# A change to a kernel

A Trainium2 kernel in raw Bass. Each change is traced through the code before it is run; then its result is given, and at the end why.

## The inputs

From the reference program:

~~~python
kernel_name = 'mk_seq_postln_d2_jaxref_r4_1926a8'
~~~

The reference program's inputs, by name, type and shape:

~~~text
L0_attn_x: float32 [4, 1024, 256]
L0_attn_conv_weight: float32 [256, 1, 4]
L0_attn_conv_bias: float32 [256]
L0_attn_Wr_w: float32 [256, 256]
L0_attn_Wr_b: float32 [256]
L0_attn_Wi_w: float32 [256, 256]
L0_attn_Wi_b: float32 [256]
L0_attn_log_a: float32 [256]
L0_attn_out_w: float32 [256, 256]
L0_attn_norm_w: float32 [256]
L0_ffn_W1: float32 [256, 1024]
L0_ffn_b1: float32 [1024]
L0_ffn_W2: float32 [1024, 256]
L0_ffn_b2: float32 [256]
L1_attn_in_proj_w: float32 [512, 256]
L1_attn_conv_w: float32 [256, 1, 4]
L1_attn_conv_b: float32 [256]
L1_attn_x_proj_w: float32 [33, 256]
L1_attn_dt_proj_w: float32 [256, 1]
L1_attn_dt_proj_b: float32 [256]
L1_attn_A_log: float32 [256, 16]
L1_attn_out_proj_w: float32 [256, 256]
L1_ffn_w1: float32 [256, 1024]
L1_ffn_b1: float32 [1024]
L1_ffn_w2: float32 [1024, 256]
L1_ffn_b2: float32 [256]
~~~

## The kernel

This version passes the check below. Parts that the changes do not touch are left out, as marked.

~~~python
from contextlib import ExitStack
from dataclasses import dataclass
from itertools import accumulate
import concourse.bass as bass
from concourse import mybir
from concourse.alu_op_type import AluOpType as ALU
ACT = mybir.ActivationFunctionType
F32 = mybir.dt.float32
F32R = mybir.dt.float32r
P = 128
D = 256
H = D // P
L = 1024
NSEQ = 4
T = 512
# ... lines 16 to 20 left out
FF = 1024
FB = FF // P
# ... lines 23 to 34 left out
CONV_W, CONV_B, WR_B, WI_B, LOG_A = 0, 4, 5, 6, 7
MCONV_W, MCONV_B, DT_W, DT_B, A_LOG = 8, 12, 13, 14, 15
# ... lines 37 to 43 stand in the diff
    i: int
    seq: int
# ... lines 46 to 69 left out
CHUNKS = cut()
NCHUNK = len(CHUNKS)
BLOCKS = [0, *accumulate(ch.nb for ch in CHUNKS)]
PAIRS = [0, *accumulate(ch.nj for ch in CHUNKS)]
SAVED = [0, *accumulate(0 if ch.closes else NS for ch in CHUNKS)]
def build(nc, xT, x, par, ffb, rows, gateT, outT, inT, xpT, opT, w1a, w2a, w1b, w2b, out):
    ctx = ExitStack()
    with ctx:
        def sb(name, shape, dt=F32):
            return ctx.enter_context(nc.sbuf_tensor(name, shape, dt))
        def bank(name):
            return ctx.enter_context(nc.psum_tensor(name, [P, T], F32))
        def sem(name):
            return ctx.enter_context(nc.semaphore(name))
# ... lines 84 to 90 left out
        half_bias = sb("half_bias", [P, H, 2])
# ... lines 92 to 96 left out
        gate_w = sb("gate_w", [P, H, 2 * D])
# ... lines 98 to 105 left out
        conv = sb("conv", [P, H, T])
        tg = sb("tg", [P, 2 * H, T])
# ... lines 108 to 138 left out
        row_st6 = sb("row_st6", [P, FB, 6])
        row_mv = sb("row_mv", [P, FB, 2])
# ... lines 141 to 145 left out
        pA = [bank("pA0"), bank("pA1")]
        pC = [bank("pC0"), bank("pC1")]
        pS = ctx.enter_context(nc.psum_tensor("pS", [P, 2, H, T], F32))
        def inputs(n):
            return pS[:, n % 2, :, :]
        def C_bank(n):
# ... lines 152 to 157 stand in the diff
            ln_om sq_ready d_ready g_ready b_ready h_scan out_mm sq_sum ms_ready rms_ready o_scaled o_weighed
            x1T_mm x1T_ready x1b_ready up0_mm relu0 down0_mm
            x2T_mm x2T_ready x_mm z_mm hist_ready xi_ready mconv_first mtap_ready mconv_sum tz_ready zz_ready tcv_ready v_ready
# ... lines 161 to 163 left out
        S = {n: sem(n) for n in names}
        weight_loaded = {n: sem(f"{n}_loaded") for n in "gate xp out w1_0 w2_0 in op w1_1 w2_1".split()}
        xt_loaded = [sem(f"xt_loaded{n}") for n in range(2)]
        sum_ready, ms_row, ve_ready, rstd_ready, norm_ready = (
            [sem(f"{k}{n}") for n in range(4)] for k in ("sum_ready", "ms_row", "ve", "rstd_ready", "norm"))
        LN_GATE, LN_PREP, LN_Y, LN_OUT = range(4)
# ... lines 170 to 183 left out
        def conv_done(eng, ch):
            if ch.i < EARLY:
                eng.wait_ge(S["conv_early"], H * PAD * (ch.i + 1))
            else:
                eng.wait_ge(S["conv_sum"], PAD * (ch.i + 1 - EARLY))
        @block.sync
        def _(sp):
# ... lines 191 to 193 left out
            def load(ch):
                if ch.i >= 2:
                    if ch.i - 2 < EARLY:
                        sp.wait_ge(S["conv_early"], H * PAD * (ch.i - 1))
                    else:
                        sp.wait_ge(S["tap_ready"], H * PAD * (ch.i - 1 - EARLY))
                sp.dma_start(xt[ch.side][:, :, 0:PAD + ch.T], xT[:, :, ch.seq, ch.t0:ch.t0 + PAD + ch.T]).then_inc(xt_loaded[ch.side], 16)
            def load_rows(ch):
                if ch.i > 0:
                    sp.wait_ge(sum_ready[LN_GATE], ch.i)
                g = ch.t0 // P
                sp.dma_start(xtok[:, 0:ch.nb, :], x_blocks[:, ch.seq, g:g + ch.nb, :]).then_inc(S["xtok_loaded"], 16)
            def store(ch):
                sp.wait_ge(norm_ready[LN_OUT], BLOCKS[ch.i + 1])
                g = ch.t0 // P
                sp.dma_start(out_blocks[:, ch.seq, g:g + ch.nb, :], x3b[:, 0:ch.nb, :]).then_inc(S["stored"], 16)
            def load_weights():
                def weight(n, dst, src):
                    sp.dma_start(dst, src.rearrange("(h k) n -> k h n", k=P)).then_inc(weight_loaded[n], 16)
                weight("gate", gate_w[:], gateT)
                sp.dma_start(ffb_sb[:], ffb[:]).then_inc(S["small_loaded"], 16)
                sp.dma_start(rows_sb[:], rows.rearrange("(o a) d -> o a d", o=1).to_broadcast([P, 3, D])).then_inc(S["small_loaded"], 16)
# ... lines 216 to 237 left out
        def _(pool):
# ... lines 239 to 249 left out
            def gate_scales(ch):
                c, nb, n = ch.i, ch.nb, LN_GATE
                pool.wait_ge(S["meanvar"], BLOCKS[c + 1])
                nc.gpsimd.tensor_tensor(ve[n][:, 0:nb], mv[:, 0:nb, 1], eps_rows[:, 0, 0:nb], ALU.add).then_inc(ve_ready[n], 1)
                nc.gpsimd.tensor_scalar(neg_mean[:, 0:nb], mv[:, 0:nb, 0], -1.0, None, ALU.mult).then_inc(S["neg_ready"], 1)
                pool.wait_ge(ve_ready[n], c + 1)
                nc.gpsimd.tensor_tensor(rstd[n][:, 0:nb], ve[n][:, 0:nb], minus_half[:, 0:nb], ALU.pow).then_inc(rstd_ready[n], 1)
                pool.wait_ge(S["neg_ready"], c + 1)
                pool.wait_ge(rstd_ready[n], c + 1)
                nc.gpsimd.tensor_tensor(shift[:, 0:nb], neg_mean[:, 0:nb], rstd[n][:, 0:nb], ALU.mult).then_inc(S["shift_ready"], 1)
            def row_scales(n, ch):
                c, nb = ch.i, ch.nb
                pool.wait_ge(ms_row[n], BLOCKS[c + 1])
# ... lines 263 to 265 left out
            def add_bias(n, layer, src, dst, done, ch):
                if ch.i == 0:
                    pool.wait_ge(S["b2_centred"], 2)
                pool.wait_ge(norm_ready[n], BLOCKS[ch.i + 1])
# ... lines 270 to 273 left out
            def conv_add(ch, k):
# ... lines 275 to 277 left out
                if k == 1:
                    pool.wait_ge(S["conv_first"], H * (ch.i + 1))
# ... lines 280 to 282 left out
                nc.gpsimd.tensor_tensor(conv[:, :, 0:ch.T], conv[:, :, 0:ch.T], tap[:, :, 0:ch.T], ALU.add).then_inc(S["conv_sum"], 1)
# ... lines 284 to 291 left out
            def inv_rms(ch):
                c, nb = ch.i, ch.nb
                pool.wait_ge(S["sq_sum"], BLOCKS[c + 1])
                nc.gpsimd.tensor_tensor(ms[:, 0:nb], ssq[:, 0:nb], eps_rows[:, 1, 0:nb], ALU.add).then_inc(S["ms_ready"], 1)
                pool.wait_ge(S["ms_ready"], c + 1)
                nc.gpsimd.tensor_tensor(rms[:, 0:nb], ms[:, 0:nb], minus_half[:, 0:nb], ALU.pow).then_inc(S["rms_ready"], 1)
            def rms_residual(ch):
                c = ch.i
                pool.wait_ge(S["o_scaled"], BLOCKS[c + 1])
# ... lines 301 to 306 left out
                nc.gpsimd.tensor_tensor(x1[:, 0:ch.nb, :], x1[:, 0:ch.nb, :], xtok[:, 0:ch.nb, :], ALU.add).then_inc(sum_ready[LN_GATE], 1)
# ... lines 308 to 316 left out
            def decay_steps(ch):
                c = ch.i
                pool.wait_ge(S["la_scan"], 2 * c + 2)
                nc.gpsimd.tensor_tensor(decay[:, :, 0:ch.T], st[:, 0:H, 1:1 + ch.T], st[:, 0:H, 0:ch.T], ALU.subtract).then_inc(S["dl_ready"], 1)
            def readout(ch, gate):
                if gate is not None:
                    conv_done(pool, gate)
# ... lines 324 to 330 left out
            def opening(ahead, gate, prep, scan, tail):
                if gate is not None:
                    decay_steps(gate)
# ... lines 334 to 365 stand in the diff
                save_carry(scan, 5)
                mconv_add(prep, 2)
                sum_states(scan, 6)
# ... lines 369 to 383 stand in the diff
                save_carry(scan, 12)
                sum_states(scan, 10)
                sum_states(scan, 11)
# ... lines 387 to 397 stand in the diff
                save_carry(scan, 1)
                readout(tail, gate)
                row_scales(LN_PREP, prep)
                sum_states(scan, 1)
# ... lines 402 to 408 stand in the diff
                save_carry(scan, 4)
                mconv_add(prep, 1)
# ... lines 411 to 417 left out
                inv_rms(gate)
                rms_residual(gate)
                save_carry(scan, 8)
                gate_scales(gate)
# ... lines 422 to 600 left out
        def _(act):
# ... lines 602 to 604 left out
            nc.scalar.mul(half_bias[:], par_sb[:, :, WR_B:WI_B + 1], 0.5).then_inc(S["hb_ready"], 1)
# ... lines 606 to 609 left out
            nc.scalar.activation(ls[:, 2, :], ls[:, 1, :], ACT.Ln, bias=1.0).then_inc(S["la_ln"], 1)
            act.wait_ge(S["hb_ready"], 1)
            def conv_first(ch):
                c = ch.i
                act.wait_ge(xt_loaded[ch.side], 16 * (c // 2 + 1))
                if ch.i > 0:
                    act.wait_ge(S["sq_sum"], BLOCKS[c])
                for h in range(H):
                    nc.scalar.activation(conv[:, h, 0:ch.T], xt[ch.side][:, h, 0:ch.T], ACT.Identity, bias=par_col(h, CONV_B),
                                         scale=par_col(h, CONV_W)).then_inc(S["conv_first"], 1)
            def conv_tap(ch, k, prep):
                if ch.i < EARLY:
                    return
                if k > 1:
                    act.wait_ge(S["conv_sum"], PAD * (ch.i - EARLY) + k - 1)
                elif prep is not None:
# ... lines 626 to 629 left out
            def gate_tanh(ch, w, h):
                c = ch.i
                j = H * w + h
# ... lines 633 to 639 stand in the diff
                    act.wait_ge(S["s_ready"], 2)
                act.wait_ge(S["gate_tanh"], 4 * ch.i + 2)
                for h in range(H):
                    nc.scalar.activation(decay[:, h, 0:ch.T], tg[:, h, 0:ch.T], ACT.Identity, bias=s4[:, h:h + 1],
                                         scale=s4[:, h:h + 1]).then_inc(S["lraw"], 1)
            def a_squared(ch):
                c = ch.i
                if ch.i == 0:
                    act.wait_ge(S["s_ready"], 2)
                act.wait_ge(S["gate_tanh"], 4 * c + 2)
                for h in range(H):
                    nc.scalar.activation(inj[:, h, 0:ch.T], tg[:, h, 0:ch.T], ACT.Exp, bias=s8[:, h:h + 1],
                                         scale=s8[:, h:h + 1]).then_inc(S["a2_ready"], 1)
            def decays(ch):
                act.wait_ge(S["dl_ready"], ch.i + 1)
                nc.scalar.activation(decay[:, :, 0:ch.T], decay[:, :, 0:ch.T], ACT.Exp).then_inc(S["d_ready"], 1)
            def root_ln(ch):
                act.wait_ge(S["om_clipped"], ch.i + 1)
                nc.scalar.activation(inj[:, :, 0:ch.T], inj[:, :, 0:ch.T], ACT.Ln, scale=-1.0).then_inc(S["ln_om"], 1)
            def root_exp(ch):
                act.wait_ge(S["ln_om"], ch.i + 1)
                nc.scalar.activation(inj[:, :, 0:ch.T], inj[:, :, 0:ch.T], ACT.Exp, scale=0.5).then_inc(S["sq_ready"], 1)
            def squares(ch):
                for b in range(ch.nb):
                    act.wait_ge(S["out_mm"], PAIRS[ch.i] + b // 2 + 1)
                    nc.scalar.activation(sq[:, b, :], pC[b // 2][:, b % 2 * D:b % 2 * D + D], ACT.Square, scale=D ** -0.5,
                                         accum_out=ssq[:, b:b + 1]).then_inc(S["sq_sum"], 1)
            def over_rms(ch):
                act.wait_ge(S["rms_ready"], ch.i + 1)
                for b in range(ch.nb):
                    nc.scalar.activation(x1[:, b, :], pC[b // 2][:, b % 2 * D:b % 2 * D + D], ACT.Copy,
                                         scale=rms[:, b:b + 1]).then_inc(S["o_scaled"], 1)
# ... lines 672 to 677 left out
            def row_squares(n, ch, rows, unused):
                if n == LN_Y and ch.i > 0:
                    act.wait_ge(S["stored"], 16 * ch.i)
                for b in range(ch.nb):
                    act.wait_ge(sum_ready[n], PAIRS[ch.i] + b // 2 + 1)
# ... lines 683 to 697 left out
            def relu(layer, ch, f, before=None):
                mm, done = ((S["up0_mm"], S["relu0"]), (S["up1_mm"], S["relu1"]))[layer]
                if f == 0 and before is not None:
                    act.wait_ge((S["down1_mm"], S["down0_mm"])[layer], PAIRS[before.i + 1])
                if ch.i == 0 and layer == 0 and f == 0:
                    act.wait_ge(S["small_loaded"], 32)
                act.wait_ge(mm, FB * ch.i + f + 1)
                nc.scalar.activation(hT[:, f, 0:ch.T], pA[f % 2][:, 0:ch.T], ACT.Relu,
                                     bias=ffb_sb[:, layer, f:f + 1]).then_inc(done, 1)
            def mconv_input(ch, h):
# ... lines 708 to 711 left out
                nc.scalar.copy(xi[:, h, PAD:PAD + ch.T], pA[h][:, 0:ch.T]).then_inc(S["xi_ready"], 1)
            def mconv_first(ch, tail):
                if tail is not None:
                    act.wait_ge(S["op_mm"], PAIRS[tail.i + 1])
# ... lines 716 to 719 left out
            def mconv_tap(ch, k):
                c = ch.i
                if k > 1:
                    act.wait_ge(S["mconv_sum"], PAD * (ch.i - MEARLY) + k - 1)
# ... lines 724 to 728 left out
            def z_tanh(ch, h):
                act.wait_ge(S["z_mm"], H * ch.i + h + 1)
                nc.scalar.activation(zz[ch.side][:, h, 0:ch.T], pC[h][:, 0:ch.T], ACT.Tanh, scale=0.5).then_inc(S["tz_ready"], 1)
            def mconv_tanh(ch):
                if ch.i < MEARLY:
                    act.wait_ge(S["mconv_early"], H * PAD * (ch.i + 1))
                else:
                    act.wait_ge(S["mconv_sum"], PAD * (ch.i + 1 - MEARLY))
                nc.scalar.activation(v[:, :, 0:ch.T], cv[:, :, 0:ch.T], ACT.Tanh, scale=0.5).then_inc(S["tcv_ready"], 1)
            def x_proj_high(ch):
                act.wait_ge(S["xp_mm"], ch.i + 1)
                nc.scalar.mul(stack[ch.side][0:NXK, 0:ch.T], pA[0][0:NXK, 0:ch.T], 0.5).then_inc(S["stack_hi"], 1)
# ... lines 741 to 761 left out
            def opening(ahead, gate, prep, scan, tail):
                if gate is not None:
                    gate_tanh(gate, 0, 0)
                    gate_tanh(gate, 0, 1)
                    log_decay(gate)
                    gate_tanh(gate, 1, 0)
                    a_squared(gate)
                    gate_tanh(gate, 1, 1)
                    decays(gate)
# ... lines 771 to 826 stand in the diff
                relu(0, gate, 2)
                relu(0, gate, 3)
                relu(0, gate, 4)
                relu(0, gate, 5)
# ... lines 831 to 854 stand in the diff
                mconv_tap(prep, 1)
                z_tanh(prep, 0)
                z_tanh(prep, 1)
                mconv_tap(prep, 2)
# ... lines 859 to 871 stand in the diff
                state_decay(scan, 11)
# ... lines 873 to 883 stand in the diff
                relu(0, gate, 4)
# ... lines 885 to 917 stand in the diff
                mconv_tap(prep, 1)
# ... lines 919 to 928 left out
                squares(gate)
# ... lines 930 to 1174 left out
        def _(dve):
# ... lines 1176 to 1201 left out
            def row_stats(ch):
                dve.wait_ge(sum_ready[LN_GATE], ch.i + 1)
                for b in range(ch.nb):
                    V.bn_stats(st6[:, b, :], x1[:, b, :]).then_inc(S["stats"], 1)
            def row_moments(ch):
                dve.wait_ge(S["stats"], BLOCKS[ch.i + 1])
                for b in range(ch.nb):
                    V.bn_aggr(mv[:, b, :], st6[:, b, :]).then_inc(S["meanvar"], 1)
# ... lines 1210 to 1226 left out
            def centre_op(ch):
                if ch.i == 0:
                    dve.wait_ge(S["w2_centred"], FB)
                    centre(weight_loaded["op"], 16, lambda k: op_w[:, k, :], H, 2 + FB, S["op_centred"], 0.5)
            def centre_w2_1(ch):
                if ch.i == 0:
                    dve.wait_ge(S["op_centred"], H)
                    centre(weight_loaded["w2_1"], 16, lambda k: w2[1][:, k, :], FB, 2 + FB + H, S["w2_centred"])
                    dve.wait_ge(S["w2_centred"], 2 * FB)
            def residual(n, ch, j, mm, bank_, res, y):
                dve.wait_ge(mm, PAIRS[ch.i] + j + 1)
                rows_ = ch.pair(j)
                nb = rows_.stop - rows_.start
                V.tensor_tensor(y[:, rows_, :], bank_[:, 0:nb * D].rearrange("p (b d) -> p b d", b=nb),
                                res[:, rows_, :], ALU.add).then_inc(sum_ready[n], 1)
            def conv_early(ch):
                if ch.i >= EARLY:
                    return
                dve.wait_ge(S["conv_first"], H * (ch.i + 1))
                for k in range(1, TAPS):
                    for h in range(H):
                        if k > 1:
                            dve.wait_ge(S["conv_early"], H * (PAD * ch.i + k - 2) + h + 1)
                        V.scalar_tensor_tensor(out=conv[:, h, 0:ch.T], in0=xt[ch.side][:, h, k:k + ch.T], scalar=par_col(h, CONV_W + k),
                                               in1=conv[:, h, 0:ch.T], op0=ALU.mult, op1=ALU.add).then_inc(S["conv_early"], 1)
# ... lines 1252 to 1259 left out
            def clip_log_decay(ch):
                if ch.opens:
                    V.memset(st[:, :, 0:1], 0.0).then_inc(S["seeded"], 1)
                else:
                    end = CHUNKS[ch.i - 1].T
                    V.tensor_copy(st[:, :, 0:1], st[:, :, end:end + 1]).then_inc(S["seeded"], 1)
                dve.wait_ge(S["lraw"], H * (ch.i + 1))
                V.tensor_scalar(decay[:, :, 0:ch.T], decay[:, :, 0:ch.T], CLIP_A_LOG, None, ALU.max).then_inc(S["l_clipped"], 1)
            def log_A(ch):
                c = ch.i
                dve.wait_ge(S["seeded"], c + 1)
                dve.wait_ge(S["l_clipped"], c + 1)
                for h in range(H):
                    V.tensor_tensor_scan(st[:, h, 1:1 + ch.T], decay[:, h, 0:ch.T], clip[:].to_broadcast([P, ch.T]), st[:, h, 0:1],
                                         ALU.add, ALU.max).then_inc(S["la_scan"], 1)
            def a2_minus_1(ch):
                c = ch.i
                dve.wait_ge(S["a2_ready"], 2 * c + 2)
                V.tensor_scalar(inj[:, :, 0:ch.T], inj[:, :, 0:ch.T], 1.0, -1e-6, ALU.subtract, ALU.min).then_inc(S["om_clipped"], 1)
            def gate_input(ch):
                c = ch.i
                dve.wait_ge(S["gate_tanh"], 4 * c + 4)
                V.scalar_tensor_tensor(out=tg[:, H:, 0:ch.T], in0=tg[:, H:, 0:ch.T], scalar=1.0, in1=conv[:, :, 0:ch.T],
                                       op0=ALU.add, op1=ALU.mult).then_inc(S["g_ready"], 1)
            def scaled_input(ch):
                c = ch.i
                dve.wait_ge(S["g_ready"], c + 1)
                dve.wait_ge(S["sq_ready"], c + 1)
                V.scalar_tensor_tensor(out=tg[:, H:, 0:ch.T], in0=tg[:, H:, 0:ch.T], scalar=0.5, in1=inj[:, :, 0:ch.T],
                                       op0=ALU.mult, op1=ALU.mult).then_inc(S["b_ready"], 1)
            def recurrence(ch):
# ... lines 1291 to 1296 stand in the diff
            def history(ch):
                if 0 < ch.i <= MEARLY:
                    dve.wait_ge(S["mconv_early"], H * PAD * ch.i)
                elif ch.i > 0:
                    dve.wait_ge(S["mtap_ready"], H * PAD * (ch.i - MEARLY))
# ... lines 1302 to 1306 left out
            def z_silu(ch, h):
                dve.wait_ge(S["tz_ready"], 2 * ch.i + h + 1)
                V.scalar_tensor_tensor(out=zz[ch.side][:, h, 0:ch.T], in0=zz[ch.side][:, h, 0:ch.T], scalar=1.0, in1=pC[h][:, 0:ch.T],
                                       op0=ALU.add, op1=ALU.mult).then_inc(S["zz_ready"], 1)
# ... lines 1311 to 1371 left out
            def opening(ahead, gate, prep, scan, tail):
                if gate is not None:
                    centre_b2(gate)
                    clip_log_decay(gate)
                    log_A(gate)
                    a2_minus_1(gate)
                    gate_input(gate)
# ... lines 1379 to 1408 stand in the diff
                state_input(prep, 1)
# ... lines 1410 to 1421 stand in the diff
                state_input(prep, 4)
# ... lines 1423 to 1426 left out
            def entry(ahead, gate, prep, scan, tail):
                history(prep)
# ... lines 1429 to 1451 stand in the diff
                mconv_silu(prep)
                state_scan(scan, 8, 0)
                state_output(scan, 7)
                state_scan(scan, 8, 1)
# ... lines 1456 to 1463 stand in the diff
                state_scan(scan, 10, 0)
# ... lines 1465 to 1484 left out
                dt_x(prep)
# ... lines 1486 to 1491 stand in the diff
                state_scan(scan, 0, 1)
# ... lines 1493 to 1506 left out
                state_scan(scan, 3, 0)
# ... lines 1508 to 1528 stand in the diff
                state_scan(scan, 6, 1)
# ... lines 1530 to 1854 left out
        def _(pe):
            pe.wait_ge(S["ident_ready"], 1)
            pe.wait_ge(S["sel_ready"], 1)
            def channel_major(ch, dst, w, lo, src, done):
                for k in range(H):
                    mm = nc.tensor.matmul(dst[:, 0:ch.T], w[:, k, lo:lo + dst.shape[0]], src(k)[:, 0:ch.T], start=k == 0, stop=k == H - 1)
                mm.then_inc(done, 1)
# ... lines 1862 to 1874 left out
            def weight(ch, *names):
                if ch.i == 0:
                    for n in names:
                        pe.wait_ge(weight_loaded[n], 32 if n == "xp" else 16)
            def centred(ch, n):
                if ch.i == 0:
# ... lines 1881 to 1898 stand in the diff
                    token_major(ch, pC[j], j, lambda k, t0: st[:, H + k, 1 + t0:1 + t0 + P], out_w, H, S["out_mm"])
            def x1_transpose(ch, h, prep, tail):
# ... lines 1901 to 1903 left out
                if h == 1 and tail is not None:
# ... lines 1905 to 1910 stand in the diff
            def up(layer, ch, f, prep=None):
                c = ch.i
                xT_, xT_ready, relu, done = ((x1T, S["x1T_ready"], S["relu0"], S["up0_mm"]),
                                             (x3T, S["x3T_ready"], S["relu1"], S["up1_mm"]))[layer]
                if f == 0:
                    weight(ch, f"w1_{layer}")
                    pe.wait_ge(xT_ready, H * c + H)
                if layer == 1 and f < 2:
                    if prep is not None:
                        pe.wait_ge(S["xi_ready"], H * prep.i + f + 1)
                    else:
                        pe.wait_ge(S["dt_ready"], H * NCHUNK)
                        pe.wait_ge(S["relu1"], FB * c)
                if f >= 2:
                    pe.wait_ge(relu, FB * c + f - 1)
                channel_major(ch, pA[f % 2][:], w1[layer], f * P, lambda k: xT_[:, k, :], done)
            def down(layer, ch, j, b, gate=None, prep=None, tail=None):
                relu, done = ((S["relu0"], S["down0_mm"]), (S["relu1"], S["down1_mm"]))[layer]
                if 2 * j + b >= ch.nb:
                    return
# ... lines 1931 to 1936 stand in the diff
                    pe.wait_ge(S["zz_ready"], H * (prep.i + 1))
                pe.wait_ge(relu, FB * ch.i + FB)
                mm = token_block(pC[j], j, b, lambda k, t0: hT[:, k, t0:t0 + P], w2[layer], FB)
                if b == 1 or 2 * j + b + 1 == ch.nb:
                    mm.then_inc(done, 1)
            def x2_transpose(ch, h, gate):
                c = ch.i
                pe.wait_ge(norm_ready[LN_PREP], BLOCKS[c + 1])
                if gate is not None:
                    pe.wait_ge(S["gate_tanh"], 4 * gate.i + h + 3)
                else:
                    pe.wait_ge(S["relu0"], FB * (c + 1))
                    pe.wait_ge(S["dt_ready"], H * c)
                to_channel_major(ch, pA[h], x2[ch.side], h, S["x2T_mm"])
            def in_proj_x(ch, h):
                if h == 0:
                    weight(ch, "in")
# ... lines 1954 to 1959 stand in the diff
            def x_proj(ch, tail):
                c = ch.i
                weight(ch, "xp")
                if tail is not None:
                    pe.wait_ge(S["relu1"], FB * tail.i + FB - 1)
# ... lines 1965 to 1967 left out
                channel_major(ch, pA[0][0:NXK, :], xp_w, 0, lambda k: v[:, k, :], S["xp_mm"])
# ... lines 1969 to 1971 left out
            def dt_row(ch):
                pe.wait_ge(S["stack_ready"], ch.i + 1)
                spread(pA[0], ch, 2 * NS).then_inc(S["s_mm"], 1)
            def spread_B(ch, n):
# ... lines 1976 to 1981 stand in the diff
            def spread_C(ch, n):
                pe.wait_ge(S["h_ready"], UNITS * ch.i + H * n + 1)
                spread(C_bank(n), ch, NS + n).then_inc(S["C_mm"], 1)
            def out_proj1(ch, prep):
# ... lines 1986 to 1988 left out
                if prep is not None:
                    pe.wait_ge(sum_ready[LN_PREP], PAIRS[prep.i + 1])
                else:
                    pe.wait_ge(sum_ready[LN_OUT], PAIRS[c])
                for j in range(ch.nj):
                    token_major(ch, pC[j], j, lambda k, t0: yg[:, k, t0:t0 + P], op_w, H, S["op_mm"])
            def x3_transpose(ch, h):
                pe.wait_ge(norm_ready[LN_Y], BLOCKS[ch.i + 1])
                to_channel_major(ch, pC[h], x3, h, S["x3T_mm"])
            def opening(ahead, gate, prep, scan, tail):
                if gate is not None:
                    gate_mm(gate, 0, 0)
                    gate_mm(gate, 0, 1)
# ... lines 2002 to 2007 stand in the diff
                    up(0, gate, 1)
# ... lines 2009 to 2013 left out
                    up(0, gate, 7)
# ... lines 2015 to 2031 stand in the diff
                spread_B(prep, 1)
# ... lines 2033 to 2048 left out
                spread_B(prep, 4)
                spread_C(prep, 3)
# ... lines 2051 to 2062 stand in the diff
                spread_B(scan, 6)
                in_proj_x(prep, 0)
                in_proj_x(prep, 1)
                in_proj_z(prep, 0, tail)
                spread_C(scan, 5)
# ... lines 2068 to 2074 stand in the diff
                x_proj(prep, tail)
                spread_C(scan, 8)
# ... lines 2077 to 2092 left out
                up(0, gate, 4)
                spread_C(scan, 13)
# ... lines 2095 to 2100 stand in the diff
                down(0, gate, 0, 0, tail=tail)
# ... lines 2102 to 2108 stand in the diff
                spread_B(scan, 2)
# ... lines 2110 to 2121 stand in the diff
                spread_C(scan, 4)
                x2_transpose(prep, 1, gate)
# ... lines 2124 to 2455 left out
~~~

## The check

Each version is built for the chip and then run in the instruction-level simulator with its race detector on. The run must end, and the outputs must be finite and agree with the reference within bounds. A version can fail by a data race, a semaphore race, a deadlock, NaN or inf, wrong values, a read of memory that it has not written, or a refusal by the build. The simulator fills memory that was never written with NaN and refuses most reads of bytes that still belong to an earlier tile.

## Change 1, to the kernel above

~~~diff
--- before.py
+++ after.py
@@ -37,7 +37,8 @@
 NPAR = A_LOG + NS
 SPLITS = ((256, 256, 512), (512, 512), (512, 512), (512, 384, 128))
 ENTRY = 2
-EARLY, MEARLY = 2, 1
+EARLY, MEARLY = 4, 1
+FIRST = 3
 LAGS = LAG_AHEAD, LAG_GATE, LAG_PREP, LAG_SCAN, LAG_TAIL = -1, 0, 1, 2, 3
 @dataclass(frozen=True)
 class Chunk:
@@ -152,6 +153,8 @@
             return pS[:, n % 2, 0, :]
         def B_bank(n):
             return pS[:, n % 2, 1, :]
+        def gate_bank(ch, w, h):
+            return pS[:, w, h, :] if ch.i < FIRST else pA[h][:]
         names = """stats meanvar neg_ready shift_ready centre_stats centre_mean b2_centred op_centred w2_centred ident_zeroed ident_ready const_ready par_loaded small_loaded xp_zeroed sel_ready
             hb_ready la_neg la_exp la_ln ls_w ls_m ls_p ls_sum s_ready A_exp A_ready
             conv_first conv_early mconv_early tap_ready conv_sum gate_mm gate_tanh lraw l_clipped seeded la_scan dl_ready a2_ready om_clipped
@@ -334,32 +337,28 @@
                     inv_rms(gate)
                     rms_residual(gate)
                     gate_scales(gate)
-                conv_add(ahead, 1)
-                if gate is not None:
                     add_bias(LN_GATE, 0, x1, x1b, S["x1b_ready"], gate)
-                conv_add(ahead, 2)
-                conv_add(ahead, 3)
+                    decay_steps(ahead)
             def filling(ahead, gate, prep, scan, tail):
                 row_scales(LN_PREP, prep)
-                decay_steps(gate)
                 inv_rms(gate)
                 rms_residual(gate)
                 gate_scales(gate)
-                conv_add(ahead, 1)
                 add_bias(LN_GATE, 0, x1, x1b, S["x1b_ready"], gate)
+                decay_steps(ahead)
                 save_carry(prep, 0)
                 save_carry(prep, 1)
                 sum_states(prep, 1)
-                conv_add(ahead, 2)
                 save_carry(prep, 2)
-                conv_add(ahead, 3)
                 sum_states(prep, 2)
                 save_carry(prep, 3)
                 sum_states(prep, 3)
                 save_carry(prep, 4)
             def entry(ahead, gate, prep, scan, tail):
                 row_scales(LN_PREP, prep)
-                decay_steps(gate)
+                inv_rms(gate)
+                rms_residual(gate)
+                gate_scales(gate)
                 sum_states(scan, 4)
                 mconv_add(prep, 1)
                 sum_states(scan, 5)
@@ -369,15 +368,10 @@
                 save_carry(scan, 6)
                 save_carry(scan, 7)
                 mconv_add(prep, 3)
-                inv_rms(gate)
-                rms_residual(gate)
                 save_carry(scan, 8)
-                gate_scales(gate)
                 save_carry(scan, 9)
                 sum_states(scan, 7)
-                conv_add(ahead, 1)
                 save_carry(scan, 10)
-                conv_add(ahead, 2)
                 sum_states(scan, 8)
                 save_carry(scan, 11)
                 sum_states(scan, 9)
@@ -387,11 +381,11 @@
                 sum_states(scan, 12)
                 save_carry(scan, 13)
                 save_carry(scan, 14)
-                conv_add(ahead, 3)
                 sum_states(scan, 13)
                 sum_states(scan, 14)
                 save_carry(scan, 15)
                 add_bias(LN_GATE, 0, x1, x1b, S["x1b_ready"], gate)
+                decay_steps(ahead)
             def second(ahead, gate, prep, scan, tail):
                 save_carry(scan, 0)
                 sum_states(tail, NS - 1)
@@ -402,7 +396,6 @@
                 row_scales(LN_Y, tail)
                 save_carry(scan, 2)
                 sum_states(scan, 2)
-                decay_steps(gate)
                 save_carry(scan, 3)
                 sum_states(scan, 3)
                 sum_states(scan, 4)
@@ -633,7 +626,7 @@
                 if j == 0 and ch.i > 0:
                     act.wait_ge(S["h_scan"], H * c)
                 act.wait_ge(S["gate_mm"], 4 * c + j + 1)
-                nc.scalar.activation(tg[:, j, 0:ch.T], pA[h][:, 0:ch.T], ACT.Tanh, bias=half_bias[:, h, w:w + 1],
+                nc.scalar.activation(tg[:, j, 0:ch.T], gate_bank(ch, w, h)[:, 0:ch.T], ACT.Tanh, bias=half_bias[:, h, w:w + 1],
                                      scale=0.5).then_inc(S["gate_tanh"], 1)
             def log_decay(ch):
                 if ch.i == 0:
@@ -771,56 +764,59 @@
                     root_ln(gate)
                     root_exp(gate)
                     squares(gate)
+                conv_first(ahead)
+                if gate is not None:
                     over_rms(gate)
-                conv_first(ahead)
-                conv_tap(ahead, 1, prep)
-                if gate is not None:
+                    gate_tanh(ahead, 0, 0)
+                    gate_tanh(ahead, 0, 1)
+                    log_decay(ahead)
+                    gate_tanh(ahead, 1, 0)
+                    a_squared(ahead)
+                    gate_tanh(ahead, 1, 1)
                     normalize_gate(gate)
                     to_channel_major(S["x1T_mm"], pA[0], x1T, S["x1T_ready"], gate, 0)
                     to_channel_major(S["x1T_mm"], pA[1], x1T, S["x1T_ready"], gate, 1)
                     relu(0, gate, 0, tail)
-                conv_tap(ahead, 2, prep)
-                if gate is not None:
                     relu(0, gate, 1)
+                    decays(ahead)
+                    root_ln(ahead)
+                    root_exp(ahead)
                     relu(0, gate, 2)
                     relu(0, gate, 3)
                     relu(0, gate, 4)
                     relu(0, gate, 5)
                     relu(0, gate, 6)
                     relu(0, gate, 7)
-                conv_tap(ahead, 3, prep)
             def filling(ahead, gate, prep, scan, tail):
-                gate_tanh(gate, 0, 0)
                 row_squares(LN_PREP, prep, x2[prep.side], x1T_rows)
-                gate_tanh(gate, 0, 1)
-                log_decay(gate)
-                gate_tanh(gate, 1, 0)
-                a_squared(gate)
+                squares(gate)
+                conv_first(ahead)
+                over_rms(gate)
                 normalize(LN_PREP, prep, x2[prep.side])
                 to_channel_major(S["x2T_mm"], pA[0], x1T, S["x2T_ready"], prep, 0)
-                gate_tanh(gate, 1, 1)
-                decays(gate)
                 to_channel_major(S["x2T_mm"], pA[1], x1T, S["x2T_ready"], prep, 1)
-                root_ln(gate)
-                root_exp(gate)
                 mconv_input(prep, 0)
                 mconv_input(prep, 1)
                 mconv_first(prep, tail)
+                gate_tanh(ahead, 0, 0)
+                gate_tanh(ahead, 0, 1)
+                log_decay(ahead)
                 z_tanh(prep, 0)
                 z_tanh(prep, 1)
-                squares(gate)
                 mconv_tanh(prep)
-                over_rms(gate)
-                conv_first(ahead)
+                gate_tanh(ahead, 1, 0)
+                a_squared(ahead)
+                gate_tanh(ahead, 1, 1)
+                decays(ahead)
+                root_ln(ahead)
+                root_exp(ahead)
                 x_proj_high(prep)
-                conv_tap(ahead, 1, prep)
                 step_sizes(prep)
                 normalize_gate(gate)
                 to_channel_major(S["x1T_mm"], pA[0], x1T, S["x1T_ready"], gate, 0)
                 to_channel_major(S["x1T_mm"], pA[1], x1T, S["x1T_ready"], gate, 1)
                 state_decay(prep, 0)
                 relu(0, gate, 0, tail)
-                conv_tap(ahead, 2, prep)
                 relu(0, gate, 1)
                 state_decay(prep, 1)
                 state_decay(prep, 2)
@@ -831,24 +827,17 @@
                 relu(0, gate, 6)
                 relu(0, gate, 7)
                 state_decay(prep, 3)
-                conv_tap(ahead, 3, prep)
                 state_decay(prep, 4)
                 state_decay(prep, 5)
             def entry(ahead, gate, prep, scan, tail):
                 row_squares(LN_PREP, prep, x2[prep.side], x1T_rows)
-                gate_tanh(gate, 0, 0)
-                gate_tanh(gate, 0, 1)
-                log_decay(gate)
-                gate_tanh(gate, 1, 0)
+                squares(gate)
+                conv_first(ahead)
+                over_rms(gate)
                 normalize(LN_PREP, prep, x2[prep.side])
                 to_channel_major(S["x2T_mm"], pA[0], x1T, S["x2T_ready"], prep, 0)
-                a_squared(gate)
-                gate_tanh(gate, 1, 1)
                 state_decay(scan, 6)
                 to_channel_major(S["x2T_mm"], pA[1], x1T, S["x2T_ready"], prep, 1)
-                decays(gate)
-                root_ln(gate)
-                root_exp(gate)
                 mconv_input(prep, 0)
                 mconv_input(prep, 1)
                 mconv_first(prep, tail)
@@ -859,13 +848,9 @@
                 state_decay(scan, 7)
                 state_decay(scan, 8)
                 mconv_tap(prep, 3)
-                squares(gate)
                 state_decay(scan, 9)
                 mconv_tanh(prep)
-                over_rms(gate)
-                conv_first(ahead)
                 x_proj_high(prep)
-                conv_tap(ahead, 1, prep)
                 step_sizes(prep)
                 state_decay(scan, 10)
                 normalize_gate(gate)
@@ -873,11 +858,9 @@
                 state_decay(scan, 12)
                 to_channel_major(S["x1T_mm"], pA[0], x1T, S["x1T_ready"], gate, 0)
                 to_channel_major(S["x1T_mm"], pA[1], x1T, S["x1T_ready"], gate, 1)
-                conv_tap(ahead, 2, prep)
                 relu(0, gate, 0, tail)
                 state_decay(scan, 13)
                 relu(0, gate, 1)
-                conv_tap(ahead, 3, prep)
                 relu(0, gate, 2)
                 state_decay(scan, 14)
                 relu(0, gate, 3)
@@ -885,33 +868,33 @@
                 relu(0, gate, 5)
                 relu(0, gate, 6)
                 state_decay(scan, 15)
+                gate_tanh(ahead, 0, 0)
+                gate_tanh(ahead, 0, 1)
+                log_decay(ahead)
+                gate_tanh(ahead, 1, 0)
+                a_squared(ahead)
+                gate_tanh(ahead, 1, 1)
+                decays(ahead)
+                root_ln(ahead)
+                root_exp(ahead)
                 relu(0, gate, 7)
             def second(ahead, gate, prep, scan, tail):
                 seed_x3(tail)
                 state_decay(scan, 0)
                 state_decay(scan, 1)
                 row_squares(LN_PREP, prep, x2[prep.side], x1T_rows)
-                gate_tanh(gate, 0, 0)
                 state_decay(scan, 2)
                 state_decay(scan, 3)
                 row_squares(LN_Y, tail, x3, x3b)
-                gate_tanh(gate, 0, 1)
-                log_decay(gate)
-                gate_tanh(gate, 1, 0)
                 normalize(LN_PREP, prep, x2[prep.side])
                 state_decay(scan, 4)
                 to_channel_major(S["x2T_mm"], pA[0], x1T, S["x2T_ready"], prep, 0)
-                a_squared(gate)
-                gate_tanh(gate, 1, 1)
                 normalize(LN_Y, tail, x3)
                 state_decay(scan, 5)
                 x3_channel_major(tail, 0, gate)
                 x3_channel_major(tail, 1, gate)
                 state_decay(scan, 6)
                 to_channel_major(S["x2T_mm"], pA[1], x1T, S["x2T_ready"], prep, 1)
-                decays(gate)
-                root_ln(gate)
-                root_exp(gate)
                 mconv_input(prep, 0)
                 mconv_input(prep, 1)
                 mconv_first(prep, tail)
@@ -1291,6 +1274,8 @@
                 c = ch.i
                 dve.wait_ge(S["d_ready"], c + 1)
                 dve.wait_ge(S["b_ready"], c + 1)
+                if c > 0:
+                    dve.wait_ge(S["out_mm"], PAIRS[c])
                 for h in range(H):
                     V.tensor_tensor_scan(st[:, H + h, 1:1 + ch.T], decay[:, h, 0:ch.T], tg[:, H + h, 0:ch.T], st[:, H + h, 0:1],
                                          ALU.mult, ALU.add).then_inc(S["h_scan"], 1)
@@ -1379,30 +1364,36 @@
                     scaled_input(gate)
                     recurrence(gate)
                     centre_w2_0(gate)
+                conv_early(ahead)
+                if gate is not None:
                     row_stats(gate)
                     row_moments(gate)
-                conv_early(ahead)
+                    clip_log_decay(ahead)
+                    log_A(ahead)
+                    a2_minus_1(ahead)
+                    gate_input(ahead)
+                    scaled_input(ahead)
+                    recurrence(ahead)
             def filling(ahead, gate, prep, scan, tail):
                 centre_b2(gate)
                 centre_w2_0(gate)
-                centre_op(prep)
-                centre_w2_1(prep)
                 history(prep)
                 add_ffn0(prep, 0, tail)
-                clip_log_decay(gate)
-                log_A(gate)
-                a2_minus_1(gate)
-                gate_input(gate)
-                scaled_input(gate)
-                recurrence(gate)
+                conv_early(ahead)
+                row_stats(gate)
+                row_moments(gate)
                 z_silu(prep, 0)
                 z_silu(prep, 1)
                 mconv_early(prep)
                 mconv_silu(prep)
+                clip_log_decay(ahead)
+                log_A(ahead)
+                a2_minus_1(ahead)
+                gate_input(ahead)
                 x_proj_low(prep)
-                row_stats(gate)
-                row_moments(gate)
                 dt_x(prep)
+                scaled_input(ahead)
+                recurrence(ahead)
                 state_input(prep, 0)
                 state_scan(prep, 0, 0)
                 state_scan(prep, 0, 1)
@@ -1410,12 +1401,13 @@
                 state_scan(prep, 1, 0)
                 state_output(prep, 0)
                 state_scan(prep, 1, 1)
+                centre_op(prep)
                 state_input(prep, 2)
                 state_scan(prep, 2, 0)
                 state_output(prep, 1)
                 state_scan(prep, 2, 1)
+                centre_w2_1(prep)
                 state_input(prep, 3)
-                conv_early(ahead)
                 state_scan(prep, 3, 0)
                 state_output(prep, 2)
                 state_scan(prep, 3, 1)
@@ -1429,23 +1421,20 @@
                 add_ffn0(prep, 0, tail)
                 if prep.nj == 2:
                     add_ffn0(prep, 1, tail)
-                clip_log_decay(gate)
-                log_A(gate)
-                a2_minus_1(gate)
                 state_scan(scan, 5, 0)
-                gate_input(gate)
                 state_output(scan, 4)
                 state_scan(scan, 5, 1)
+                conv_early(ahead)
                 state_input(scan, 6)
                 state_scan(scan, 6, 0)
-                scaled_input(gate)
-                recurrence(gate)
                 state_output(scan, 5)
                 z_silu(prep, 0)
                 z_silu(prep, 1)
                 state_scan(scan, 6, 1)
                 state_input(scan, 7)
                 state_scan(scan, 7, 0)
+                row_stats(gate)
+                row_moments(gate)
                 state_output(scan, 6)
                 state_scan(scan, 7, 1)
                 state_input(scan, 8)
@@ -1456,8 +1445,6 @@
                 state_input(scan, 9)
                 state_scan(scan, 9, 0)
                 x_proj_low(prep)
-                row_stats(gate)
-                row_moments(gate)
                 state_output(scan, 8)
                 state_scan(scan, 9, 1)
                 state_input(scan, 10)
@@ -1486,6 +1473,12 @@
                 state_output(scan, 14)
                 state_input(prep, 0)
                 state_scan(scan, 15, 1)
+                clip_log_decay(ahead)
+                log_A(ahead)
+                a2_minus_1(ahead)
+                gate_input(ahead)
+                scaled_input(ahead)
+                recurrence(ahead)
             def second(ahead, gate, prep, scan, tail):
                 state_scan(scan, 0, 0)
                 state_output(tail, 15)
@@ -1508,21 +1501,15 @@
                 state_output(scan, 2)
                 state_scan(scan, 3, 1)
                 state_input(scan, 4)
-                clip_log_decay(gate)
                 state_scan(scan, 4, 0)
-                log_A(gate)
                 state_output(scan, 3)
                 state_scan(scan, 4, 1)
                 state_input(scan, 5)
-                a2_minus_1(gate)
                 state_scan(scan, 5, 0)
-                gate_input(gate)
                 state_output(scan, 4)
                 state_scan(scan, 5, 1)
                 state_input(scan, 6)
                 state_scan(scan, 6, 0)
-                scaled_input(gate)
-                recurrence(gate)
                 state_output(scan, 5)
                 z_silu(prep, 0)
                 z_silu(prep, 1)
@@ -1881,18 +1868,23 @@
                     pe.wait_ge(*{"w2_0": (S["w2_centred"], FB), "op": (S["op_centred"], H), "w2_1": (S["w2_centred"], 2 * FB)}[n])
             def gate_mm(ch, w, h):
                 c = ch.i
-                if w == 0:
+                if w == 0 and h == 0:
+                    weight(ch, "gate")
+                    conv_done(pe, ch)
+                if c < FIRST:
+                    if c > 0:
+                        pe.wait_ge(S["gate_tanh"], 4 * (c - 1) + H * w + h + 1)
+                elif w == 0:
                     if h == 0:
-                        weight(ch, "gate")
-                        conv_done(pe, ch)
-                        if c > 0:
-                            pe.wait_ge(S["relu0"], FB * c)
+                        pe.wait_ge(S["relu0"], FB * c)
                 else:
                     pe.wait_ge(S["gate_tanh"], 4 * c + h + 1)
-                channel_major(ch, pA[h][:], gate_w, w * D + h * P, lambda k: conv[:, k, :], S["gate_mm"])
+                channel_major(ch, gate_bank(ch, w, h), gate_w, w * D + h * P, lambda k: conv[:, k, :], S["gate_mm"])
             def out_proj0(ch, prep):
                 weight(ch, "out")
-                if prep is not None:
+                if prep is not None and ch.i < FIRST:
+                    pe.wait_ge(sum_ready[LN_PREP], PAIRS[ch.i])
+                elif prep is not None:
                     pe.wait_ge(S["zz_ready"], H * (prep.i + 1))
                 pe.wait_ge(S["h_scan"], H * (ch.i + 1))
                 for j in range(ch.nj):
@@ -1905,6 +1897,8 @@
                     pe.wait_ge(S["relu1"], FB * (tail.i + 1))
                 elif h == 1 and prep is not None:
                     pe.wait_ge(S["xi_ready"], H * (prep.i + 1))
+                if h == 0 and 0 < c < FIRST:
+                    pe.wait_ge(S["z_mm"], H * c)
                 pe.wait_ge(S["gate_tanh"], 4 * c + 4)
                 pe.wait_ge(norm_ready[LN_GATE], BLOCKS[c + 1])
                 to_channel_major(ch, pA[h], x1, h, S["x1T_mm"])
@@ -1931,6 +1925,8 @@
                 centred(ch, f"w2_{layer}")
                 if layer == 0 and tail is not None:
                     pe.wait_ge(sum_ready[LN_OUT], PAIRS[tail.i + 1])
+                if layer == 0 and 0 < ch.i < FIRST:
+                    pe.wait_ge(S["zz_ready"], H * ch.i)
                 if layer == 1 and gate is not None:
                     pe.wait_ge(S["o_scaled"], BLOCKS[gate.i + 1])
                 elif layer == 1 and prep is not None:
@@ -1954,6 +1950,8 @@
                     pe.wait_ge(S["x2T_ready"], H * ch.i + H)
                 channel_major(ch, pA[h][:], in_w, h * P, lambda k: x1T[:, k, :], S["x_mm"])
             def in_proj_z(ch, h, tail):
+                if ch.i + 1 < FIRST:
+                    pe.wait_ge(S["o_scaled"], BLOCKS[ch.i + 2])
                 if tail is not None:
                     pe.wait_ge(S["x3T_ready"], H * tail.i + h + 1)
                 channel_major(ch, pC[h][:], in_w, (H + h) * P, lambda k: x1T[:, k, :], S["z_mm"])
@@ -1976,6 +1974,8 @@
                 c = ch.i
                 if n == 0:
                     pe.wait_ge(S["stack_ready"], c + 1)
+                if c == 0 and n < 2:
+                    pe.wait_ge(S["gate_tanh"], 4 * FIRST)
                 if NS * c + n >= 2:
                     pe.wait_ge(S["h_ready"], UNITS * c + H * (n - 1))
                 spread(B_bank(n), ch, n).then_inc(S["B_mm"], 1)
@@ -2002,6 +2002,10 @@
                     gate_mm(gate, 1, 0)
                     gate_mm(gate, 1, 1)
                     out_proj0(gate, prep)
+                    gate_mm(ahead, 0, 0)
+                    gate_mm(ahead, 0, 1)
+                    gate_mm(ahead, 1, 0)
+                    gate_mm(ahead, 1, 1)
                     x1_transpose(gate, 0, prep, tail)
                     x1_transpose(gate, 1, prep, tail)
                     up(0, gate, 0)
@@ -2015,17 +2019,17 @@
                     down(0, gate, 0, 0, tail=tail)
                     down(0, gate, 0, 1)
             def filling(ahead, gate, prep, scan, tail):
-                gate_mm(gate, 0, 0)
-                gate_mm(gate, 0, 1)
-                gate_mm(gate, 1, 0)
-                gate_mm(gate, 1, 1)
+                out_proj0(gate, prep)
                 x2_transpose(prep, 0, gate)
                 x2_transpose(prep, 1, gate)
                 in_proj_x(prep, 0)
                 in_proj_x(prep, 1)
+                gate_mm(ahead, 0, 0)
+                gate_mm(ahead, 0, 1)
+                gate_mm(ahead, 1, 0)
+                gate_mm(ahead, 1, 1)
                 in_proj_z(prep, 0, tail)
                 in_proj_z(prep, 1, tail)
-                out_proj0(gate, prep)
                 x_proj(prep, tail)
                 dt_row(prep)
                 spread_B(prep, 0)
@@ -2051,12 +2055,9 @@
                 down(0, gate, 0, 1)
                 spread_B(prep, 5)
             def entry(ahead, gate, prep, scan, tail):
-                gate_mm(gate, 0, 0)
                 down(0, prep, 1, 0)
                 down(0, prep, 1, 1)
-                gate_mm(gate, 0, 1)
-                gate_mm(gate, 1, 0)
-                gate_mm(gate, 1, 1)
+                out_proj0(gate, prep)
                 x2_transpose(prep, 0, gate)
                 spread_C(scan, 4)
                 x2_transpose(prep, 1, gate)
@@ -2068,7 +2069,6 @@
                 spread_B(scan, 7)
                 spread_C(scan, 6)
                 in_proj_z(prep, 1, tail)
-                out_proj0(gate, prep)
                 spread_B(scan, 8)
                 spread_C(scan, 7)
                 spread_B(scan, 9)
@@ -2095,6 +2095,10 @@
                 up(0, gate, 5)
                 up(0, gate, 6)
                 up(0, gate, 7)
+                gate_mm(ahead, 0, 0)
+                gate_mm(ahead, 0, 1)
+                gate_mm(ahead, 1, 0)
+                gate_mm(ahead, 1, 1)
                 spread_B(scan, 15)
                 spread_C(scan, 14)
                 spread_B(prep, 0)
@@ -2102,7 +2106,6 @@
                 down(0, gate, 0, 1)
                 spread_C(scan, 15)
             def second(ahead, gate, prep, scan, tail):
-                gate_mm(gate, 0, 0)
                 spread_B(scan, 1)
                 down(0, prep, 1, 0)
                 spread_C(scan, 0)
@@ -2110,12 +2113,9 @@
                 down(0, prep, 1, 1)
                 spread_C(scan, 1)
                 out_proj1(tail, prep)
-                gate_mm(gate, 0, 1)
                 spread_B(scan, 3)
                 spread_C(scan, 2)
-                gate_mm(gate, 1, 0)
                 spread_B(scan, 4)
-                gate_mm(gate, 1, 1)
                 x2_transpose(prep, 0, gate)
                 spread_C(scan, 3)
                 spread_B(scan, 5)
~~~

### Trace

1. The diff, hunk by hunk.
- Constants: EARLY 2→4; new FIRST = 3. `gate_bank`: pS[:, w, h, :] for ch.i < 3, else pA[h].
- Pool opening, filling, entry, second: `conv_add(ahead, …)` goes; `decay_steps(ahead)` follows `add_bias(LN_GATE, …)`; entry's inv_rms, rms_residual and gate_scales move up.
- ACT: `gate_tanh` reads gate_bank. Gate work (tanh, log_decay, a_squared, decays, root) is now for `ahead` in opening, filling and entry, and leaves second.
- DVE: `recurrence` gains an out_mm wait; the scans move to `ahead`; conv_early and the centring move.
- PE: new waits in gate_mm, out_proj0, x1_transpose, down, in_proj_z and spread_B; gate_mm calls move to `ahead`.

2. Which chunks meet which phase? LAGS are -1, 0, 1, 2, 3 and ENTRY = 2. Opening runs with gate None, then with gate 0 and ahead 1. Filling emits states of prep and none of scan, so gate 1, prep 0, ahead 2. Entry continues that chunk as scan (from state_scan 5), so scan 0, prep 1, gate 2, ahead 3. The new `pe.wait_ge(S["gate_tanh"], 4 * FIRST)` in spread_B of chunk 0 agrees: chunks 0, 1 and 2 are gated by filling. Second no longer gates chunk 3, which entry has taken.

3. New PSUM use. Does a gate matmul collide with B/C spreads in pS? Chunks 0 to 2 own pS[:, w, h, :], four separate T-wide fp32 tiles of 512 × 4 = 2048 bytes, one bank each. A second use of a tile waits on `4 * (c - 1) + H * w + h + 1` tanhs, exactly the reader of that tile. The first spreads wait for 12 tanhs. Spread_B n=0 and n=1 take pS[:, 0, 1] and pS[:, 1, 1]; spread_C waits for h_ready, which lies after its B. This closes.

4. Opening, gate 0 and ahead 1, single buffers. conv_first(1) overwrites conv after `act.wait_ge(S["sq_sum"], BLOCKS[c])`; squares(0) follows out_mm, which follows h_scan, which follows gate_input(0). gate_tanh(1, 0, 0) waits `S["h_scan"], H * c` = 2, so tg, decay and inj of chunk 0 have been read. log_A(1) writes st[:, 0:H], while out_proj0(0) reads st[:, H + k]. recurrence(1) writes the latter half only after `S["out_mm"], PAIRS[c]`. The seed touches column 0, and out_proj0 reads from column 1.

5. Opening waits: does it progress? ACT reaches normalize_gate(0) after gate_tanh(1, 1, 1), needing gate_mm(1), conv_early(1) and conv_first(1), all earlier on their queues. Pool then passes `pool.wait_ge(norm_ready[n], BLOCKS[ch.i + 1])` in add_bias(0) and does decay_steps(1). ACT's decays(1) stands after normalize_gate(0) and relu(0, gate, 1), so dl_ready can reach 2. Opening closes.

6. Does x2_transpose(0) overwrite pA before the relus of chunk 0 are through, now that gate_mm's relu0 wait no longer precedes it? It waits norm_ready[LN_PREP], which follows add_ffn0, down0_mm and `pe.wait_ge(relu, FB * ch.i + FB)`. Ordered. Likewise out_proj0(1) into pC waits `sum_ready[LN_PREP], PAIRS[ch.i]`, after the residual has read pC.

7. Filling, gate 1, ahead 2. Pool's queue: row_scales, inv_rms(1), rms_residual(1), gate_scales(1), `add_bias(LN_GATE, 0, x1, x1b, …, gate)`, `decay_steps(ahead)`. ACT's queue: …, gate_tanh(2, 1, 1), `decays(ahead)`, root_ln, root_exp, x_proj_high(0), step_sizes(0), `normalize_gate(gate)`. decays(2) does `act.wait_ge(S["dl_ready"], ch.i + 1)`, value 3. dl_ready is raised once per decay_steps: chunk 0 and chunk 1 in opening give 2, so the third is decay_steps(2). That call follows add_bias(1) on Pool, which waits norm_ready[LN_GATE] >= BLOCKS[2]. The blocks of chunk 1 (256 tokens, two blocks) are normalised by normalize_gate(1), whose body is left out; its name and the norm_ready[LN_GATE] waits before x1's transposes point to it as the only source.

8. Can another route free that? Pool's waits sit in its own stream, so decay_steps(2) cannot pass the blocked add_bias. The Trainium skill's PSUM page describes the ScalarE queue as strict FIFO, so normalize_gate(1) cannot pass decays(2). The ring is decays(2) → decay_steps(2) → add_bias(1) → normalize_gate(1) → decays(2). The removed line `decay_steps(gate)` stood before inv_rms, free of the ring.

9. Entry, gate 2, ahead 3, with every line of ACT's part printed. ACT: `relu(0, gate, 6)`, `state_decay(scan, 15)`, `gate_tanh(ahead, 0, 0)`, …, `root_exp(ahead)`, `relu(0, gate, 7)`. gate_tanh(3, 0, 0) waits `S["gate_mm"], 4 * c + j + 1` = 13, where chunks 0 to 2 have given 12. PE's gate_mm(3, 0, 0) has c = 3, not below FIRST, so it takes `pe.wait_ge(S["relu0"], FB * c)`, 24. Chunks 0 and 1 give 16; relus 0 to 6 of chunk 2 bring 23. The 24th is relu(0, gate, 7), behind the blocked tanh. A second ring, independent of the left-out normalisation body.

10. Remaining places. The EARLY change: conv_early now serves chunks 0 to 3, and conv_tap returns for them; chunk 4 first uses the taps, with counts taken relative to EARLY in conv_done, load and conv_tap. These close as printed. out_proj0(2) in entry waits `PAIRS[2]` of LN_PREP, supplied by add_ffn0(1, 0) and, where present, (1, 1), whose down calls precede it on PE. No fault there.

11. Weighing: no race showed on the printed path up to filling. The first stop should be filling's ring over dl_ready and norm_ready; should the left-out body differ, entry's ring over gate_mm = 13 and relu0 = 24 stops every schedule anyway. The forecast is a deadlock.

Verdict before the run: it deadlocks (chance of passing: 3 in 100).

### Result

The version deadlocked.

~~~text
DeadlockException: Deadlock detected!
simulate(): machine quiescent with 26 timeline(s) still parked — deadlock:
  core 0 I-1446: parked on SemWait { wait: SyncWait { sync_type: semaphore, id: 138, ant_name: Some("dl_ready"), wait_mode: sem_ge_imm, wait_value: Some(3), wait_reg: None }, receive_overhead_ns: 8 }
  core 0 I-185: parked on SemWait { wait: SyncWait { sync_type: semaphore, id: 225, ant_name: Some("norm0"), wait_mode: sem_ge_imm, wait_value: Some(4), wait_reg: None }, receive_overhead_ns: 35 }
[cut]
~~~

## Trying a fix

Steps 7 and 8: I-1446 is decays(2) at `dl_ready` 3, I-185 add_bias(1) at `norm0` 4; the rest is cut. Step 9's ring also needs mending. A third: entry's early gate_scales(2) holds mconv_add(1), hence mconv_tap 2, state_decay 7, likely state_scan 7, and row_moments(2).

~~~diff
--- before.py
+++ after.py
@@ -345,6 +345,6 @@
                 rms_residual(gate)
                 gate_scales(gate)
+                decay_steps(ahead)
                 add_bias(LN_GATE, 0, x1, x1b, S["x1b_ready"], gate)
-                decay_steps(ahead)
                 save_carry(prep, 0)
                 save_carry(prep, 1)
@@ -359,5 +359,4 @@
                 inv_rms(gate)
                 rms_residual(gate)
-                gate_scales(gate)
                 sum_states(scan, 4)
                 mconv_add(prep, 1)
@@ -370,4 +369,5 @@
                 mconv_add(prep, 3)
                 save_carry(scan, 8)
+                gate_scales(gate)
                 save_carry(scan, 9)
                 sum_states(scan, 7)
@@ -869,4 +869,5 @@
                 relu(0, gate, 6)
                 state_decay(scan, 15)
+                relu(0, gate, 7)
                 gate_tanh(ahead, 0, 0)
                 gate_tanh(ahead, 0, 1)
@@ -878,5 +879,4 @@
                 root_ln(ahead)
                 root_exp(ahead)
-                relu(0, gate, 7)
             def second(ahead, gate, prep, scan, tail):
                 seed_x3(tail)
~~~

In filling, decay_steps(2) needs only log_A(2), which precedes any need of normalize_gate(1). In entry, the eighth relu brings relu0 to 24 before gate_tanh(3, 0, 0), and the Pool adds the convolution taps before waiting for the moments. No count changes. The risk is a race or a further ring among left-out bodies and phases, since chunk 3 is now gated a phase early. A pass is somewhat likelier than not. Chance of passing: 66 in 100.

The patched version passed the check.

The run confirms that nothing is left parked, on the simulator; the patched version was not run on a chip. It cures the rings, but no hunk was tested alone. The `gate_scales` ring rests on left-out bodies, so its hunk is unproven. "needs only log_A(2)" is too narrow: `decay_steps(2)` also queues behind `gate_scales(1)`. Given up: the bias add before `decay_steps(2)`, the early scales. Opening has `decays(ahead)` behind `relu(0, gate, 1)`. In filling, PE's order of `up` and the spreads, on which that order would depend, is partly left out.

## Why change 1 failed

The deciding rule is the code's waits together with in-order queues; the Trainium skill's PSUM page states strict FIFO for ScalarE and GpSimdE. Before the change Pool ran `decay_steps(gate)` ahead of `inv_rms(gate)`, so that ACT's `decays(gate)` could stand before the normalisation. Unsatisfiable semaphore waits are among the skill's causes of a kernel hang, so a chip should hang too (not run).

The trace in hindsight. The forecast was right, and steps 7 and 8 decided it. Step 1 misdescribes Pool's `second`: the diff takes only `decay_steps(gate)` out of it, and neither removes a `conv_add` nor adds `decay_steps(ahead)` there; the forecast does not rest on this. Steps 7 and 8 took the increment of `normalize_gate` from its name, its body being left out; the parked norm0 wait supports that reading. Step 9's second ring recounts, but it was not run, since filling stops earlier; the patched version has not got it, as `relu(0, gate, 7)` now precedes the tanhs. The trace did not follow entry's earlier `gate_scales(gate)`, which Pool ran before `mconv_add(prep, 1)` while DVE's `row_stats(gate)` stands behind `state_scan(scan, 7, 0)`. The try's ring through these lines also went unrun and rests in part on left-out bodies. Step 6 rests partly on the left-out `add_ffn0`.

To carry over. When work for the next chunk is moved ahead on several in-order queues, follow each moved wait to its producer's new place, and check that neither that producer nor anything before it on its queue waits, directly or through other queues, on work queued behind the moved wait.
